# CIN kernel: small-pair work moved later in the step, small weights loaded once and copied across quadrants, and the second-layer weight load moved to another queue in parts

A Trainium2 kernel in raw Bass, reviewed for correctness before it was run.

## The reference

~~~python
import numpy as np
import jax
import jax.numpy as jnp
def _softmax(x, axis=-1):
    return jax.nn.softmax(x, axis=axis)
def _gelu(x):
    return jax.nn.gelu(x, approximate=True)
def _silu(x):
    return jax.nn.silu(x)
def _sigmoid(x):
    return jax.nn.sigmoid(x)
def _layernorm(x, axis=-1, eps=1e-05):
    m = jnp.mean(x, axis=axis, keepdims=True)
    v = jnp.var(x, axis=axis, keepdims=True)
    return (x - m) / jnp.sqrt(v + eps)
def _scatter_add(tgt, idx, src, axis=0):
    return tgt.at[idx].add(src)
def _segment_sum(src, seg, n):
    return jax.ops.segment_sum(src, seg, n)
kernel_name = 'mk_rec_standalone_d1_rec_r8_6adf0b'
def setup_inputs(seed: int=0):
    np.random.seed(seed)
    _w = jnp.asarray
    def _rec_inputs():
        import jax
        import jax.numpy as jnp
        _rk = jax.random.key(seed)
        r_x = -0.000611745 + 1.00059 * jax.random.normal(jax.random.fold_in(_rk, 1), (512, 39, 64), jnp.float32)
        return r_x
    r_x = _rec_inputs()
    def _L0_rec_setup():
        import jax, jax.numpy as jnp
        import numpy as np
        B, M, D = (1024, 39, 64)
        H1, H2 = (128, 128)
        def _cin_forward(x, Ws):
            x0 = x
            h = x
            outs = []
            for W in Ws:
                h = jnp.einsum('bid,bjd,ijh->bhd', x0, h, W)
                outs.append(h)
            out = jnp.concatenate(outs, axis=1)
            return out.sum(axis=-1)
        key = jax.random.key(seed)
        kx, k0, k1 = jax.random.split(key, 3)
        x = jax.random.normal(kx, (B, M, D), dtype=jnp.float32)
        W0 = jax.random.uniform(k0, (M, M, H1), minval=-0.05, maxval=0.05, dtype=jnp.float32)
        W1 = jax.random.uniform(k1, (M, H1, H2), minval=-0.05, maxval=0.05, dtype=jnp.float32)
        return {'x': x, 'W0': W0, 'W1': W1}
    _L0_rec_all = _L0_rec_setup()
    _L0_rec_in = {k: v for k, v in _L0_rec_all.items() if k in ('W0', 'W1')}
    del _L0_rec_all
    return {'r_x': r_x, 'L0_rec_W0': _L0_rec_in['W0'], 'L0_rec_W1': _L0_rec_in['W1']}
def reference(r_x, L0_rec_W0, L0_rec_W1):
    import jax
    import jax.numpy as jnp
    def _L0_rec_ref(x, W0, W1):
        import jax, jax.numpy as jnp
        import numpy as np
        B, M, D = (1024, 39, 64)
        H1, H2 = (128, 128)
        def _cin_forward(x, Ws):
            x0 = x
            h = x
            outs = []
            for W in Ws:
                h = jnp.einsum('bid,bjd,ijh->bhd', x0, h, W)
                outs.append(h)
            out = jnp.concatenate(outs, axis=1)
            return out.sum(axis=-1)
        return _cin_forward(x, (W0, W1))
    y = _L0_rec_ref(r_x, L0_rec_W0, L0_rec_W1)
    return y
_drawn_inputs = setup_inputs
def setup_inputs(seed=0):
    import zlib
    import numpy as np
    out = dict(_drawn_inputs(seed))
    spreads = {}
    factors = {}
    for name, (base, spread) in spreads.items():
        noise = np.random.default_rng([zlib.crc32(name.encode()), seed]).standard_normal(out[name].shape)
        drawn = base * np.exp(spread * noise) if base else spread * noise
        out[name] = jnp.asarray(drawn.astype(out[name].dtype))
    for name, factor in factors.items():
        out[name] = (out[name] * factor).astype(out[name].dtype)
    return out
~~~

## The kernel before

This version passed the check below.

~~~python
from contextlib import ExitStack
import concourse.bass as bass
from concourse import mybir
F32 = mybir.dt.float32
F32R = mybir.dt.float32r
ALU = mybir.AluOpType
PRODUCTS = [(0, 2), (2, 4), (4, 0), (0, 1), (2, 3), (1, 3)]
OFFSETS = [[19, 22, 31, 15, 27], [14, 15, 28, 9, 19], [29, 1, 12, 30, 14]]
EXTRA_START = [0, 0, 13, 13, 26]
THIRD = 13
SMALL_PAIRS = (11, 3, 2)
SMALL_SQUARES = [(24, 15), (11, 2)]
LOAD_GROUPS = [(0, 2), (1, 3), (4,)]
FULL = [0, 1, 2]
SPLIT = [3, 4, 5]
LONE = 5
def pair_places(fields):
    extra = 128 - 3 * fields
    groups = [[((k + offset[r]) % fields, (k + offset[s]) % fields) for r, s in PRODUCTS]
              for offset in OFFSETS for k in range(fields)]
    extras = [[(EXTRA_START[r] + m, EXTRA_START[s] + m) for r, s in PRODUCTS[:LONE]] for m in range(extra)]
    first, thirds, width = SMALL_PAIRS
    small = [((first + m * THIRD + e) % fields, (first + (m + 1) * THIRD + e) % fields)
             for m in range(thirds) for e in range(width)]
    small += [(start + m, start + m) for start, n in SMALL_SQUARES for m in range(n)]
    every = [frozenset(pair) for row in groups + extras for pair in row] + [frozenset(pair) for pair in small]
    assert len(every) == len(set(every)) == fields * (fields + 1) // 2
    return groups, extras, small
def cin_kernel(nc: bass.Bass, x_fields: bass.AP, x_dims: bass.AP, w_groups: bass.AP, w_extras: bass.AP,
               w_small: bass.AP, w1: bass.AP, out: bass.AP):
    P, PAIRS, FIELDS = x_dims.shape
    HID = w1.shape[2]
    DIM = P // 2
    COLS = 2 * PAIRS * DIM
    STEP = 1024
    STEP_B = STEP // DIM
    STEPS = COLS // STEP
    BANK = 512
    SUBS = STEP // BANK
    PAIRS_B = STEP_B // 2
    PER_BANK = PAIRS_B // 2
    ROUND = P // STEP_B
    ROUNDS = STEPS // ROUND
    NT = 5
    EXTRA = P - 3 * FIELDS
    SMALL = w_small.shape[1]
    SMALL_MIXED = SMALL_PAIRS[1] * SMALL_PAIRS[2]
    NS = len(SPLIT)
    TILES = len(FULL) + NS + 1
    GW = 48
    ONES = FIELDS
    PIECE_STEPS = 4
    PIECE_PAIRS = PIECE_STEPS * PAIRS_B
    QUAD = 32
    SQUARE_TILES = [t for t, (r, s) in enumerate(PRODUCTS[:LONE]) if EXTRA_START[r] == EXTRA_START[s]]
    MIXED_TILES = SQUARE_TILES[0]
    assert SQUARE_TILES == list(range(MIXED_TILES, LONE))
    ctx = ExitStack()
    with ctx:
        def sb(name, shape, dt=F32):
            return ctx.enter_context(nc.sbuf_tensor(name, shape, dt))
        def sem(name):
            return ctx.enter_context(nc.semaphore(name))
        operands = sb("operands", [P, 2, NT, STEP])
        small_operands = sb("small_operands", [P, 2, 2, STEP])
        products = sb("products", [P, len(FULL) + 2, STEP])
        full_prod = products[:, 0:len(FULL), :]
        split_prod = products[:, len(FULL):len(FULL) + 2, :]
        split_hi = sb("split_hi", [P, NS, STEP], F32R)
        split_lo = sb("split_lo", [P, NS, STEP], F32R)
        small_prod = sb("small_prod", [P, STEP])
        small_parts = sb("small_parts", [P, 2, STEP], F32R)
        h1 = sb("h1", [P, STEP])
        h1_t = sb("h1_t", [P, PAIRS_B, HID])
        x_turned = sb("x_turned", [P, 2, PIECE_PAIRS, FIELDS])
        x_diag = sb("x_diag", [P, PAIRS_B, 2 * GW])
        gram = sb("gram", [P, FIELDS + 1, P])
        w1_sb = sb("w1_sb", [P, FIELDS, HID])
        w_full = sb("w_full", [P, len(PRODUCTS), HID])
        w_hi = sb("w_hi", [P, NS, HID], F32R)
        w_lo = sb("w_lo", [P, NS, HID], F32R)
        w_small_sum = sb("w_small_sum", [P, HID])
        w_small_parts = sb("w_small_parts", [P, HID], F32R)
        w_back = gram[:, 0:len(PRODUCTS), :]
        w_small_back = gram[:, len(PRODUCTS), :]
        ident = sb("ident", [P, P])
        out_sb = sb("out_sb", [P, 2 * HID])
        def bank(name):
            return ctx.enter_context(nc.psum_tensor(name, [P, BANK], F32))
        acc = [[bank(f"acc{p}{s}") for s in range(SUBS)] for p in range(2)]
        h1_t_ps = bank("h1_t_ps")
        out_ps = bank("out_ps")
        gram_ps = [bank("gram_ps0"), bank("gram_ps1")]
        zeroed = sem("zeroed")
        small_zeroed = sem("small_zeroed")
        ident_zeroed = sem("ident_zeroed")
        ident_ready = sem("ident_ready")
        diag_zeroed = sem("diag_zeroed")
        diag_ready = sem("diag_ready")
        w_loaded = sem("w_loaded")
        w_small_loaded = sem("w_small_loaded")
        w_summed = sem("w_summed")
        w_small_summed = sem("w_small_summed")
        w_hi_ready = sem("w_hi_ready")
        w_lo_ready = sem("w_lo_ready")
        w_small_hi_ready = sem("w_small_hi_ready")
        w_small_lo_ready = sem("w_small_lo_ready")
        w1_loaded = sem("w1_loaded")
        operands_loaded = [[sem(f"operands{''.join(map(str, tiles))}_loaded{p}") for p in range(2)]
                           for tiles in LOAD_GROUPS]
        small_operands_loaded = [sem("small_operands_loaded0"), sem("small_operands_loaded1")]
        first_odd_loaded = sem("first_odd_loaded")
        x_turned_loaded = [sem("x_turned_loaded0"), sem("x_turned_loaded1")]
        full_ready = sem("full_ready")
        split_ready = sem("split_ready")
        hi_ready = sem("hi_ready")
        lo_ready = sem("lo_ready")
        small_ready = sem("small_ready")
        small_hi_ready = sem("small_hi_ready")
        small_lo_ready = sem("small_lo_ready")
        tile_done = sem("tile_done")
        h1_ready = sem("h1_ready")
        x_diag_ready = sem("x_diag_ready")
        h1_transposed = sem("h1_transposed")
        h1_t_ready = sem("h1_t_ready")
        gram_done = sem("gram_done")
        gram_ready = sem("gram_ready")
        round_done = sem("round_done")
        round_copied = sem("round_copied")
        out_stored = sem("out_stored")
        ORDER = [("full", 0), ("split", 0), ("small", 0), ("full", 1), ("split", 1), ("split", 2), ("full", 2)]
        PLACE = {what: n for n, what in enumerate(ORDER)}
        def tiles_through(n, what):
            return n * TILES + PLACE[what] + 1
        def load_group_dmas(tiles):
            return 3 * len(tiles) + sum(EXTRA_START.index(EXTRA_START[r]) == r for r in tiles)
        def loads_through(n, s, dmas):
            return (n - s % 2) * (8 * dmas) + 16 * dmas
        SMALL_DMAS = 2 * (2 + len(SMALL_SQUARES))
        block = ctx.enter_context(nc.Block())
        def load_small(eng, done, n, s):
            c0 = n * STEP
            first, thirds, width = SMALL_PAIRS
            for copy in range(2):
                at = (s % 2) * 2 * QUAD + copy * QUAD
                for side in range(2):
                    row = first + side * THIRD
                    src = x_fields[row:row + thirds * THIRD, bass.ds(c0, STEP)]\
                        .rearrange("(m e) c -> m e c", e=THIRD)[:, 0:width, :]
                    eng.dma_start(small_operands[at:at + SMALL_MIXED, (s // 2) % 2, side, :], src).then_inc(done, 16)
                at += SMALL_MIXED
                for start, rows in SMALL_SQUARES:
                    eng.dma_start(small_operands[at:at + rows, (s // 2) % 2, :, :], rows_for(start, rows, c0, 2))\
                        .then_inc(done, 16)
                    at += rows
        def rows_for(row, rows, c0, times):
            return x_fields[row:row + rows, bass.ds(c0, STEP)].unsqueeze(1).broadcast_to((rows, times, STEP))
        @block.gpsimd
        def _(pool):
            pool.wait_ge(zeroed, 2)
            for dst, way, mixed in ((w_full, 0, LONE), (w_back, 1, MIXED_TILES)):
                pool.dma_start(dst[0:3 * FIELDS, :, :], w_groups[way]).then_inc(w_loaded, 16)
                pool.dma_start(dst[3 * FIELDS:P, 0:mixed, :], w_extras[way, :, 0:mixed, :]).then_inc(w_loaded, 16)
            nc.gpsimd.memset(ident[:, :], 0.0).then_inc(ident_zeroed, 1)
            pool.wait_ge(ident_zeroed, 1)
            nc.gpsimd.affine_select(out=ident[:, :], in_=ident[:, :], compare_op=ALU.not_equal, fill=1.0, base=0,
                                    pattern=[[-1, P]], channel_multiplier=1).then_inc(ident_ready, 1)
            pool.wait_ge(small_zeroed, 3)
            for quad in range(4):
                at = quad * QUAD
                pool.dma_start(w_small_sum[at:at + SMALL, :], w_small[0]).then_inc(w_small_loaded, 16)
                pool.dma_start(w_small_back[at:at + SMALL_MIXED, :], w_small[1, 0:SMALL_MIXED, :])\
                    .then_inc(w_small_loaded, 16)
            load_small(pool, first_odd_loaded, 1, 1)
            nc.gpsimd.memset(x_diag[:, :, :], 0.0).then_inc(diag_zeroed, 1)
            pool.wait_ge(diag_zeroed, 1)
            nc.gpsimd.memset(x_diag[0:DIM, :, ONES:ONES + 1], 1.0).then_inc(diag_ready, 1)
            nc.gpsimd.memset(x_diag[DIM:P, :, GW + ONES:GW + ONES + 1], 1.0).then_inc(diag_ready, 1)
            def load_piece(q, parity):
                pool.dma_start(x_turned[:, parity, :, :],
                               x_dims[:, bass.ds(q * (2 * PIECE_PAIRS) + parity * PIECE_PAIRS, PIECE_PAIRS), :])\
                    .then_inc(x_turned_loaded[parity], 16)
            load_piece(0, 0)
            load_piece(0, 1)
            with pool.Fori(1, ROUNDS) as q:
                for parity in range(2):
                    pool.wait_ge(x_diag_ready, q * (2 * ROUND) + 2 * ((parity + 1) * PIECE_STEPS - ROUND))
                    load_piece(q, parity)
        @block.sync
        def _(sp):
            def load_group(n, s, group):
                if s >= 2:
                    sp.wait_ge(full_ready, (n - 1) * len(FULL))
                done = operands_loaded[group][s % 2]
                c0 = n * STEP
                for r in LOAD_GROUPS[group]:
                    for g in range(3):
                        a = OFFSETS[g][r]
                        sp.dma_start(operands[g * FIELDS:(g + 1) * FIELDS, s % 2, r, :],
                                     x_fields[a:a + FIELDS, bass.ds(c0, STEP)]).then_inc(done, 16)
                    if EXTRA_START.index(EXTRA_START[r]) == r:
                        same = EXTRA_START.count(EXTRA_START[r])
                        sp.dma_start(operands[3 * FIELDS:P, s % 2, r:r + same, :],
                                     rows_for(EXTRA_START[r], EXTRA, c0, same)).then_inc(done, 16)
            def load_step(n, s, small=True):
                for group in range(len(LOAD_GROUPS)):
                    load_group(n, s, group)
                if small:
                    if s >= 3 and s % 2 == 1:
                        sp.wait_ge(small_ready, n - 1)
                    load_small(sp, small_operands_loaded[((s + 1) // 2) % 2], n + 1, s + 1)
            load_group(0, 0, 0)
            load_group(0, 0, 1)
            sp.wait_ge(small_zeroed, 3)
            load_small(sp, small_operands_loaded[0], 0, 0)
            load_group(0, 0, 2)
            load_step(1, 1)
            load_step(2, 2)
            load_step(3, 3)
            sp.dma_start(w1_sb[:, :, :], w1.rearrange("i j h -> j i h")).then_inc(w1_loaded, 16)
            with sp.Fori(0, ROUNDS - 1) as q:
                for s in range(4, ROUND + 4):
                    load_step(q * ROUND + s, s)
            for s in range(4, ROUND):
                load_step((ROUNDS - 1) * ROUND + s, s, small=s < ROUND - 1)
        def small_halves(s):
            even, odd = slice(0, 2 * QUAD), slice(2 * QUAD, P)
            return (even, odd) if s % 2 == 0 else (odd, even)
        @block.vector
        def _(dve):
            nc.vector.memset(w_full[:, :, :], 0.0).then_inc(zeroed, 1)
            nc.vector.memset(w_back, 0.0).then_inc(zeroed, 1)
            nc.vector.memset(w_small_sum[:, :], 0.0).then_inc(small_zeroed, 1)
            nc.vector.memset(w_small_back, 0.0).then_inc(small_zeroed, 1)
            nc.vector.memset(small_operands[:, :, :, :], 0.0).then_inc(small_zeroed, 1)
            def sum_weights():
                dve.wait_ge(w_loaded, 64)
                nc.vector.tensor_tensor(w_full[:, :, :], w_full[:, :, :], w_back, ALU.add).then_inc(w_summed, 1)
                dve.wait_ge(w_small_loaded, 128)
                nc.vector.tensor_tensor(w_small_sum[:, :], w_small_sum[:, :], w_small_back, ALU.add)\
                    .then_inc(w_small_summed, 1)
            def split_weights():
                dve.wait_ge(w_hi_ready, 1)
                nc.vector.tensor_tensor(w_lo[:, :, :], w_full[:, SPLIT[0]:SPLIT[0] + NS, :], w_hi[:, :, :].bitcast(F32),
                                        ALU.subtract).then_inc(w_lo_ready, 1)
                dve.wait_ge(w_small_hi_ready, 1)
                for at in (QUAD, 3 * QUAD):
                    quad = w_small_parts[at:at + QUAD, :]
                    nc.vector.tensor_tensor(quad, w_small_sum[at:at + QUAD, :], quad.bitcast(F32),
                                            ALU.subtract).then_inc(w_small_lo_ready, 1)
            def product(n, s, t):
                r, u = PRODUCTS[t]
                return operands[:, s % 2, r, :], operands[:, s % 2, u, :]
            def full(n, s, j):
                if s >= 1:
                    dve.wait_ge(tile_done, tiles_through(n - 1, ("full", j)))
                a, b = product(n, s, FULL[j])
                nc.vector.tensor_tensor(full_prod[:, j, :], a, b, ALU.mult).then_inc(full_ready, 1)
            def split(n, s, j):
                if s >= 1 or j >= 2:
                    dve.wait_ge(lo_ready, n * NS + max(j - 1, 0))
                a, b = product(n, s, SPLIT[j])
                nc.vector.tensor_tensor(split_prod[:, j % 2, :], a, b, ALU.mult).then_inc(split_ready, 1)
            def low(n, s, j):
                dve.wait_ge(hi_ready, n * NS + j + 1)
                nc.vector.tensor_tensor(split_lo[:, j, :], split_prod[:, j % 2, :], split_hi[:, j, :].bitcast(F32),
                                        ALU.subtract).then_inc(lo_ready, 1)
            def small(n, s):
                if s == 0:
                    dve.wait_ge(first_odd_loaded, 16 * SMALL_DMAS)
                turn = (s // 2) % 2
                dve.wait_ge(small_operands_loaded[turn],
                            (n - s % 4) * (8 * SMALL_DMAS) + 16 * SMALL_DMAS * (1 + turn))
                if s >= 1:
                    dve.wait_ge(small_lo_ready, n)
                nc.vector.tensor_tensor(small_prod[:, :], small_operands[:, (s // 2) % 2, 0, :],
                                        small_operands[:, (s // 2) % 2, 1, :], ALU.mult).then_inc(small_ready, 2)
            def small_low(n, s):
                dve.wait_ge(small_hi_ready, n + 1)
                hi, lo = small_halves(s)
                nc.vector.tensor_tensor(small_parts[lo, s % 2, :], small_prod[hi, :],
                                        small_parts[hi, s % 2, :].bitcast(F32), ALU.subtract).then_inc(small_lo_ready, 1)
            def step(n, s):
                dve.wait_ge(operands_loaded[0][s % 2], loads_through(n, s, load_group_dmas(LOAD_GROUPS[0])))
                full(n, s, 0)
                if s == 0:
                    sum_weights()
                dve.wait_ge(operands_loaded[1][s % 2], loads_through(n, s, load_group_dmas(LOAD_GROUPS[1])))
                split(n, s, 0)
                if s % 2 == 0:
                    small(n, s)
                if s == 0:
                    split_weights()
                low(n, s, 0)
                split(n, s, 1)
                small_low(n, s)
                split(n, s, 2)
                dve.wait_ge(operands_loaded[2][s % 2], loads_through(n, s, load_group_dmas(LOAD_GROUPS[2])))
                full(n, s, 1)
                low(n, s, 1)
                low(n, s, 2)
                full(n, s, 2)
            step(0, 0)
            step(1, 1)
            with dve.Fori(0, ROUNDS - 1) as q:
                for s in range(2, ROUND + 2):
                    step(q * ROUND + s, s)
            for s in range(2, ROUND):
                step((ROUNDS - 1) * ROUND + s, s)
        @block.scalar
        def _(act):
            act.wait_ge(w_summed, 1)
            nc.scalar.copy(w_hi[:, :, :], w_full[:, SPLIT[0]:SPLIT[0] + NS, :]).then_inc(w_hi_ready, 1)
            act.wait_ge(w_small_summed, 1)
            nc.scalar.copy(w_small_parts[:, :], w_small_sum[:, :]).then_inc(w_small_hi_ready, 1)
            def high(n, s, j):
                act.wait_ge(split_ready, n * NS + j + 1)
                if s >= 1:
                    act.wait_ge(tile_done, tiles_through(n - 1, ("split", j)))
                nc.scalar.copy(split_hi[:, j, :], split_prod[:, j % 2, :]).then_inc(hi_ready, 1)
            def take_h1(n, s):
                act.wait_ge(tile_done, n * TILES)
                if s >= 2:
                    act.wait_ge(h1_transposed, 2 * (n - 1))
                for sub in range(SUBS):
                    nc.scalar.copy(h1[:, sub * BANK:(sub + 1) * BANK], acc[(s - 1) % 2][sub][:, :]).then_inc(h1_ready, 1)
            def spread_x(n, s):
                piece, in_piece = divmod((s - 1) % ROUND, PIECE_STEPS)
                if s == 1:
                    act.wait_ge(diag_ready, 2)
                if in_piece == 0:
                    act.wait_ge(x_turned_loaded[piece], (n - s) * (16 // ROUND) + 16 * ((s - 1) // ROUND + 1))
                if s >= 2:
                    act.wait_ge(gram_done, 2 * (n - 1))
                for parity in range(2):
                    lo = parity * DIM
                    nc.scalar.copy(x_diag[lo:lo + DIM, :, parity * GW:parity * GW + FIELDS],
                                   x_turned[lo:lo + DIM, piece, in_piece * PAIRS_B:(in_piece + 1) * PAIRS_B, :])\
                        .then_inc(x_diag_ready, 1)
            def take_h1_t(n, s, half):
                act.wait_ge(h1_transposed, 2 * n - 1 + half)
                nc.scalar.copy(h1_t[:, half * PER_BANK:(half + 1) * PER_BANK, :],
                               h1_t_ps[:, :].rearrange("p (t j) -> p t j", j=HID)).then_inc(h1_t_ready, 1)
            def take_gram(n, s, half):
                act.wait_ge(gram_done, 2 * n - 1 + half)
                b0 = (s - 1) % ROUND * STEP_B + half * PAIRS_B
                src = gram_ps[half][:, 0:PAIRS_B * GW].rearrange("j (b c) -> j b c", c=GW)[:, :, 0:FIELDS + 1]
                dst = gram[:, :, b0:b0 + PAIRS_B].rearrange("j i b -> j b i")
                nc.scalar.copy(dst, src).then_inc(gram_ready, 1)
            def take_round(q):
                act.wait_ge(round_done, q + 1)
                nc.scalar.copy(out_sb[:, :], out_ps[:, 0:2 * HID]).then_inc(round_copied, 1)
                act.wait_ge(round_copied, q + 1)
                act.dma_start(out[bass.ds(q * P, P), :], out_sb[:, :]).then_inc(out_stored, 16)
            def small_high(n, s):
                act.wait_ge(small_ready, n - s % 2 + 2)
                if s >= 2:
                    act.wait_ge(tile_done, tiles_through(n - 2, ("small", 0)))
                hi, _ = small_halves(s)
                nc.scalar.copy(small_parts[hi, s % 2, :], small_prod[hi, :]).then_inc(small_hi_ready, 1)
            def step(n, s, q=None, lag=True, ahead=True):
                if lag:
                    take_h1(n, s)
                    spread_x(n, s)
                    take_h1_t(n, s, 0)
                if ahead:
                    high(n + 1, s + 1, 0)
                    small_high(n + 1, s + 1)
                if lag:
                    take_h1_t(n, s, 1)
                if s == ROUND + 1:
                    take_round(q)
                if ahead:
                    high(n + 1, s + 1, 1)
                if lag:
                    take_gram(n, s, 0)
                if ahead:
                    high(n + 1, s + 1, 2)
                if lag:
                    take_gram(n, s, 1)
                if s == ROUND + 1:
                    act.wait_ge(out_stored, q * 16 + 16)
            step(-1, -1, lag=False)
            step(0, 0, lag=False)
            step(1, 1)
            with act.Fori(0, ROUNDS - 1) as q:
                for s in range(2, ROUND + 2):
                    step(q * ROUND + s, s, q)
            for s in range(2, ROUND + 1):
                step((ROUNDS - 1) * ROUND + s, s, ahead=s < ROUND - 1)
            take_round(ROUNDS - 1)
            act.wait_ge(out_stored, ROUNDS * 16)
        @block.tensor
        def _(pe):
            def add(n, s, what, passes):
                first, last = PLACE[what] == 0, PLACE[what] == TILES - 1
                if first and s >= 2:
                    pe.wait_ge(h1_ready, 2 * (n - 1))
                for p, (w, z) in enumerate(passes):
                    for sub in range(SUBS):
                        done = nc.tensor.matmul(acc[s % 2][sub][:, :], w, z[:, sub * BANK:(sub + 1) * BANK],
                                                start=first and p == 0, stop=last and p == len(passes) - 1)
                done.then_inc(tile_done, 1)
            def full(n, s, j):
                pe.wait_ge(full_ready, n * len(FULL) + j + 1)
                add(n, s, ("full", j), [(w_full[:, FULL[j], :], full_prod[:, j, :])])
            def split(n, s, j):
                pe.wait_ge(lo_ready, n * NS + j + 1)
                hi, lo = split_hi[:, j, :], split_lo[:, j, :]
                add(n, s, ("split", j), [(w_hi[:, j, :], hi), (w_hi[:, j, :], lo), (w_lo[:, j, :], hi)])
            def small(n, s):
                pe.wait_ge(small_lo_ready, n + 1)
                add(n, s, ("small", 0), [(w_small_parts[:, :], small_parts[:, s % 2, :])])
            def turn_h1(n, s, half):
                if half == 0:
                    pe.wait_ge(h1_ready, 2 * n)
                if s >= 2 or half:
                    pe.wait_ge(h1_t_ready, 2 * (n - 1) + half)
                for t in range(PER_BANK):
                    c0 = half * BANK + t * P
                    done = nc.tensor.transpose(h1_t_ps[:, t * P:(t + 1) * P], h1[:, c0:c0 + P], ident[:, :])
                done.then_inc(h1_transposed, 1)
            def sum_gram(n, s, half):
                pe.wait_ge(h1_t_ready, 2 * n - 1 + half)
                pe.wait_ge(x_diag_ready, 2 * n)
                if s >= 2:
                    pe.wait_ge(gram_ready, 2 * (n - 1) - 1 + half)
                for t in range(PER_BANK):
                    pair = half * PER_BANK + t
                    done = nc.tensor.matmul(gram_ps[half][:, t * 2 * GW:(t + 1) * 2 * GW], h1_t[:, pair, :],
                                            x_diag[:, pair, :], start=True, stop=True)
                done.then_inc(gram_done, 1)
            def end_round(n):
                pe.wait_ge(gram_ready, 2 * n)
                nc.tensor.transpose(out_ps[:, 0:HID], gram[:, ONES, :], ident[:, :])
                for i in range(FIELDS):
                    done = nc.tensor.matmul(out_ps[:, HID:2 * HID], gram[:, i, :], w1_sb[:, i, :],
                                            start=i == 0, stop=i == FIELDS - 1)
                done.then_inc(round_done, 1)
            def step(n, s):
                lag = s >= 1
                if s == 0:
                    pe.wait_ge(w_summed, 1)
                full(n, s, 0)
                if s == 0:
                    pe.wait_ge(w_lo_ready, 1)
                split(n, s, 0)
                if lag:
                    turn_h1(n, s, 0)
                if s == 0:
                    pe.wait_ge(w_small_lo_ready, 2)
                small(n, s)
                if s == ROUND + 1:
                    end_round(n - 1)
                full(n, s, 1)
                if lag:
                    turn_h1(n, s, 1)
                split(n, s, 1)
                if lag:
                    sum_gram(n, s, 0)
                split(n, s, 2)
                if lag:
                    sum_gram(n, s, 1)
                full(n, s, 2)
            step(0, 0)
            pe.wait_ge(ident_ready, 1)
            step(1, 1)
            pe.wait_ge(w1_loaded, 16)
            with pe.Fori(0, ROUNDS - 1) as q:
                for s in range(2, ROUND + 2):
                    step(q * ROUND + s, s)
                pe.wait_ge(round_copied, q + 1)
            for s in range(2, ROUND):
                step((ROUNDS - 1) * ROUND + s, s)
            for half in range(2):
                turn_h1(STEPS, ROUND, half)
            for half in range(2):
                sum_gram(STEPS, ROUND, half)
            end_round(STEPS)
def kernel(r_x, L0_rec_W0, L0_rec_W1):
    import numpy as _np
    import concourse.bacc as _bacc
    from concourse import mybir as _mybir
    from concourse.bass_utils import run_bass_kernel_spmd as _run
    x, w0, w1 = (_np.asarray(a) for a in (r_x, L0_rec_W0, L0_rec_W1))
    batch, fields, dim = x.shape
    by_field = x.transpose(1, 0, 2).reshape(fields, batch * dim)
    groups, extras, small = (_np.array(pairs) for pairs in pair_places(fields))
    def both_ways(pairs):
        return _np.stack([w0[pairs[..., 0], pairs[..., 1]], w0[pairs[..., 1], pairs[..., 0]]])
    laid_out = (("x_fields", _np.concatenate([by_field, by_field])),
                ("x_dims", x.reshape(batch // 2, 2, fields, dim).transpose(1, 3, 0, 2).reshape(2 * dim, batch // 2, fields)),
                ("w_groups", both_ways(groups)), ("w_extras", both_ways(extras)), ("w_small", both_ways(small)),
                ("w1", w1))
    nc = _bacc.Bacc("TRN2", target_bir_lowering=False, num_devices=1)
    arrays, args = {}, []
    for name, a in laid_out:
        a = _np.ascontiguousarray(a)
        arrays[f"in_{name}"] = a
        args.append(nc.dram_tensor(f"in_{name}", a.shape, _mybir.dt.from_np(a.dtype), kind="ExternalInput").ap())
    out_shape = (batch, w0.shape[2] + w1.shape[2])
    args.append(nc.dram_tensor("out", out_shape, _mybir.dt.float32, kind="ExternalOutput").ap())
    cin_kernel(nc, *args)
    r = _run(nc, [arrays], core_ids=[0])
    return r.results[0]["out"]
~~~

## The change

The change shortens start-up and smooths each step. The small-pair weights are loaded once into 32 partitions and spread to the four quadrants by ScalarE and VectorE, instead of being loaded four times. The small-pair product, its high and low parts and its matmul move behind the first two split tiles on every engine. The load of `w1` leaves the sync queue and goes to the Pool queue in three parts, spaced by `x_diag_ready`, so that it does not crowd the operand loads of the first steps; the sync loop now starts at step 3.

~~~diff
--- before.py
+++ after.py
@@ -51,8 +51,10 @@
     ONES = FIELDS
     PIECE_STEPS = 4
     PIECE_PAIRS = PIECE_STEPS * PAIRS_B
     QUAD = 32
+    W1_PARTS = 3
+    assert FIELDS % W1_PARTS == 0
     SQUARE_TILES = [t for t, (r, s) in enumerate(PRODUCTS[:LONE]) if EXTRA_START[r] == EXTRA_START[s]]
     MIXED_TILES = SQUARE_TILES[0]
     assert SQUARE_TILES == list(range(MIXED_TILES, LONE))
     ctx = ExitStack()
@@ -78,12 +80,12 @@
         w1_sb = sb("w1_sb", [P, FIELDS, HID])
         w_full = sb("w_full", [P, len(PRODUCTS), HID])
         w_hi = sb("w_hi", [P, NS, HID], F32R)
         w_lo = sb("w_lo", [P, NS, HID], F32R)
-        w_small_sum = sb("w_small_sum", [P, HID])
+        w_small_sum = sb("w_small_sum", [QUAD, HID])
         w_small_parts = sb("w_small_parts", [P, HID], F32R)
         w_back = gram[:, 0:len(PRODUCTS), :]
-        w_small_back = gram[:, len(PRODUCTS), :]
+        w_small_back = gram[0:QUAD, len(PRODUCTS), :]
         ident = sb("ident", [P, P])
         out_sb = sb("out_sb", [P, 2 * HID])
         def bank(name):
             return ctx.enter_context(nc.psum_tensor(name, [P, BANK], F32))
@@ -127,9 +129,9 @@
         gram_ready = sem("gram_ready")
         round_done = sem("round_done")
         round_copied = sem("round_copied")
         out_stored = sem("out_stored")
-        ORDER = [("full", 0), ("split", 0), ("small", 0), ("full", 1), ("split", 1), ("split", 2), ("full", 2)]
+        ORDER = [("full", 0), ("split", 0), ("full", 1), ("split", 1), ("small", 0), ("split", 2), ("full", 2)]
         PLACE = {what: n for n, what in enumerate(ORDER)}
         def tiles_through(n, what):
             return n * TILES + PLACE[what] + 1
         def load_group_dmas(tiles):
@@ -165,13 +167,10 @@
             pool.wait_ge(ident_zeroed, 1)
             nc.gpsimd.affine_select(out=ident[:, :], in_=ident[:, :], compare_op=ALU.not_equal, fill=1.0, base=0,
                                     pattern=[[-1, P]], channel_multiplier=1).then_inc(ident_ready, 1)
             pool.wait_ge(small_zeroed, 3)
-            for quad in range(4):
-                at = quad * QUAD
-                pool.dma_start(w_small_sum[at:at + SMALL, :], w_small[0]).then_inc(w_small_loaded, 16)
-                pool.dma_start(w_small_back[at:at + SMALL_MIXED, :], w_small[1, 0:SMALL_MIXED, :])\
-                    .then_inc(w_small_loaded, 16)
+            pool.dma_start(w_small_sum[0:SMALL, :], w_small[0]).then_inc(w_small_loaded, 16)
+            pool.dma_start(w_small_back[0:SMALL_MIXED, :], w_small[1, 0:SMALL_MIXED, :]).then_inc(w_small_loaded, 16)
             load_small(pool, first_odd_loaded, 1, 1)
             nc.gpsimd.memset(x_diag[:, :, :], 0.0).then_inc(diag_zeroed, 1)
             pool.wait_ge(diag_zeroed, 1)
             nc.gpsimd.memset(x_diag[0:DIM, :, ONES:ONES + 1], 1.0).then_inc(diag_ready, 1)
@@ -181,8 +180,14 @@
                                x_dims[:, bass.ds(q * (2 * PIECE_PAIRS) + parity * PIECE_PAIRS, PIECE_PAIRS), :])\
                     .then_inc(x_turned_loaded[parity], 16)
             load_piece(0, 0)
             load_piece(0, 1)
+            for part in range(W1_PARTS):
+                if part:
+                    pool.wait_ge(x_diag_ready, 4 * part)
+                i0 = part * (FIELDS // W1_PARTS)
+                pool.dma_start(w1_sb[:, i0:i0 + FIELDS // W1_PARTS, :],
+                               w1[i0:i0 + FIELDS // W1_PARTS].rearrange("i j h -> j i h")).then_inc(w1_loaded, 16)
             with pool.Fori(1, ROUNDS) as q:
                 for parity in range(2):
                     pool.wait_ge(x_diag_ready, q * (2 * ROUND) + 2 * ((parity + 1) * PIECE_STEPS - ROUND))
                     load_piece(q, parity)
@@ -215,14 +220,12 @@
             load_small(sp, small_operands_loaded[0], 0, 0)
             load_group(0, 0, 2)
             load_step(1, 1)
             load_step(2, 2)
-            load_step(3, 3)
-            sp.dma_start(w1_sb[:, :, :], w1.rearrange("i j h -> j i h")).then_inc(w1_loaded, 16)
             with sp.Fori(0, ROUNDS - 1) as q:
-                for s in range(4, ROUND + 4):
+                for s in range(3, ROUND + 3):
                     load_step(q * ROUND + s, s)
-            for s in range(4, ROUND):
+            for s in range(3, ROUND):
                 load_step((ROUNDS - 1) * ROUND + s, s, small=s < ROUND - 1)
         def small_halves(s):
             even, odd = slice(0, 2 * QUAD), slice(2 * QUAD, P)
             return (even, odd) if s % 2 == 0 else (odd, even)
@@ -235,20 +238,20 @@
             nc.vector.memset(small_operands[:, :, :, :], 0.0).then_inc(small_zeroed, 1)
             def sum_weights():
                 dve.wait_ge(w_loaded, 64)
                 nc.vector.tensor_tensor(w_full[:, :, :], w_full[:, :, :], w_back, ALU.add).then_inc(w_summed, 1)
-                dve.wait_ge(w_small_loaded, 128)
+                dve.wait_ge(w_small_loaded, 32)
                 nc.vector.tensor_tensor(w_small_sum[:, :], w_small_sum[:, :], w_small_back, ALU.add)\
                     .then_inc(w_small_summed, 1)
             def split_weights():
                 dve.wait_ge(w_hi_ready, 1)
                 nc.vector.tensor_tensor(w_lo[:, :, :], w_full[:, SPLIT[0]:SPLIT[0] + NS, :], w_hi[:, :, :].bitcast(F32),
                                         ALU.subtract).then_inc(w_lo_ready, 1)
-                dve.wait_ge(w_small_hi_ready, 1)
+                dve.wait_ge(w_small_hi_ready, 2)
                 for at in (QUAD, 3 * QUAD):
-                    quad = w_small_parts[at:at + QUAD, :]
-                    nc.vector.tensor_tensor(quad, w_small_sum[at:at + QUAD, :], quad.bitcast(F32),
-                                            ALU.subtract).then_inc(w_small_lo_ready, 1)
+                    nc.vector.tensor_tensor(w_small_parts[at:at + QUAD, :], w_small_sum[:, :],
+                                            w_small_parts[0:QUAD, :].bitcast(F32), ALU.subtract)\
+                        .then_inc(w_small_lo_ready, 1)
             def product(n, s, t):
                 r, u = PRODUCTS[t]
                 return operands[:, s % 2, r, :], operands[:, s % 2, u, :]
             def full(n, s, j):
@@ -286,20 +289,23 @@
                 if s == 0:
                     sum_weights()
                 dve.wait_ge(operands_loaded[1][s % 2], loads_through(n, s, load_group_dmas(LOAD_GROUPS[1])))
                 split(n, s, 0)
-                if s % 2 == 0:
-                    small(n, s)
+                split(n, s, 1)
                 if s == 0:
                     split_weights()
                 low(n, s, 0)
-                split(n, s, 1)
-                small_low(n, s)
-                split(n, s, 2)
                 dve.wait_ge(operands_loaded[2][s % 2], loads_through(n, s, load_group_dmas(LOAD_GROUPS[2])))
                 full(n, s, 1)
+                split(n, s, 2)
                 low(n, s, 1)
-                low(n, s, 2)
+                if s % 2 == 0:
+                    small(n, s)
+                    low(n, s, 2)
+                    small_low(n, s)
+                else:
+                    small_low(n, s)
+                    low(n, s, 2)
                 full(n, s, 2)
             step(0, 0)
             step(1, 1)
             with dve.Fori(0, ROUNDS - 1) as q:
@@ -311,9 +317,10 @@
         def _(act):
             act.wait_ge(w_summed, 1)
             nc.scalar.copy(w_hi[:, :, :], w_full[:, SPLIT[0]:SPLIT[0] + NS, :]).then_inc(w_hi_ready, 1)
             act.wait_ge(w_small_summed, 1)
-            nc.scalar.copy(w_small_parts[:, :], w_small_sum[:, :]).then_inc(w_small_hi_ready, 1)
+            for at in (0, 2 * QUAD):
+                nc.scalar.copy(w_small_parts[at:at + QUAD, :], w_small_sum[:, :]).then_inc(w_small_hi_ready, 1)
             def high(n, s, j):
                 act.wait_ge(split_ready, n * NS + j + 1)
                 if s >= 1:
                     act.wait_ge(tile_done, tiles_through(n - 1, ("split", j)))
@@ -364,9 +371,8 @@
                     spread_x(n, s)
                     take_h1_t(n, s, 0)
                 if ahead:
                     high(n + 1, s + 1, 0)
-                    small_high(n + 1, s + 1)
                 if lag:
                     take_h1_t(n, s, 1)
                 if s == ROUND + 1:
                     take_round(q)
@@ -377,8 +383,10 @@
                 if ahead:
                     high(n + 1, s + 1, 2)
                 if lag:
                     take_gram(n, s, 1)
+                if ahead:
+                    small_high(n + 1, s + 1)
                 if s == ROUND + 1:
                     act.wait_ge(out_stored, q * 16 + 16)
             step(-1, -1, lag=False)
             step(0, 0, lag=False)
@@ -446,17 +454,17 @@
                     pe.wait_ge(w_lo_ready, 1)
                 split(n, s, 0)
                 if lag:
                     turn_h1(n, s, 0)
+                full(n, s, 1)
+                if s == ROUND + 1:
+                    end_round(n - 1)
+                if lag:
+                    turn_h1(n, s, 1)
+                split(n, s, 1)
                 if s == 0:
                     pe.wait_ge(w_small_lo_ready, 2)
                 small(n, s)
-                if s == ROUND + 1:
-                    end_round(n - 1)
-                full(n, s, 1)
-                if lag:
-                    turn_h1(n, s, 1)
-                split(n, s, 1)
                 if lag:
                     sum_gram(n, s, 0)
                 split(n, s, 2)
                 if lag:
@@ -464,9 +472,9 @@
                 full(n, s, 2)
             step(0, 0)
             pe.wait_ge(ident_ready, 1)
             step(1, 1)
-            pe.wait_ge(w1_loaded, 16)
+            pe.wait_ge(w1_loaded, 16 * W1_PARTS)
             with pe.Fori(0, ROUNDS - 1) as q:
                 for s in range(2, ROUND + 2):
                     step(q * ROUND + s, s)
                 pe.wait_ge(round_copied, q + 1)
~~~

## The check

The check is the build for the chip, then a run in the instruction-level simulator with its race detector on. The run must end, and the outputs must be finite and agree with the reference within bounds. The ways it can end:

A. it passes
B. a data race: two accesses to the same memory (SBUF, PSUM or DRAM) that nothing orders, a PSUM bank conflict among them
C. a semaphore race: a wait that different increments can meet, or an increment or clear that is not ordered with a wait and can change what the wait sees
D. deadlock or hang: instructions wait on each other for ever, whether the build finds the cycle, the simulator stops, or the run times out
E. NaN or inf turns up in an output or on the way
F. wrong values: finite, but they differ from the reference by more than the check allows
G. a read of memory that was never written or still holds another tile's data, or an access out of bounds
H. the build refuses the kernel: no space, an operand or instruction that the hardware rules do not allow, or a check of the builder such as low-precision accumulation
I. the chip stops the program with an error

## The review, before the run

**Least trusted: the paced load of `w1` against the wait in TensorE.** The Pool queue issues part 0 at once, then runs `pool.wait_ge(x_diag_ready, 4 * part)` before parts 1 and 2, so it waits for 4 and then 8. Only ScalarE's `spread_x` raises `x_diag_ready`, by 2 per step from step 1 on. The value 4 needs `spread_x` of step 2, and 8 needs that of step 4.

TensorE runs `step(0, 0)` and `step(1, 1)`, then `pe.wait_ge(w1_loaded, 16 * W1_PARTS)`, which is 48, before its loop. All three parts must therefore land before TensorE begins step 2.

The state at that point works out as follows.
- After TensorE's step 1, `tile_done` = 14, `h1_transposed` = 2 and `gram_done` = 2.
- ScalarE finishes `step(1, 1)`. Its `high(2, 2, j)` needs `tile_done` of at most 13, and `small_high(2, 2)` needs `small_ready` 4, which VectorE reaches in step 2.
- ScalarE enters step 2. `take_h1` needs `tile_done` 14 and `h1_transposed` 2, and `spread_x` needs `gram_done` 2. All are met, so `x_diag_ready` becomes 4 and part 1 is issued.
- `take_h1_t(2, 2, 0)` then waits for `h1_transposed` 3. Only TensorE's `turn_h1(2, 2, 0)`, inside step 2, provides it.
- TensorE waits for `w1_loaded` 48 and the value stops at 32. Pool waits for `x_diag_ready` 8 and the value stops at 4.

The cycle TensorE → Pool → ScalarE → TensorE has no other exit. VectorE stops in step 3 at `full`, which needs `tile_done` 15, and the sync queue stops behind `full_ready`. The first real use of `w1_sb` is `end_round` at s = 9. A wait placed there would have worked; the old load on the sync queue depended on nothing beyond step 1's products.

**Small weights.** `w_small_sum` is [32, HID], zeroed whole, with 23 rows loaded. Two DMAs give 32, matching `wait_ge(w_small_loaded, 32)`. ScalarE writes quadrants 0 and 2 and raises `w_small_hi_ready` to 2. VectorE waits for 2 and writes quadrants 1 and 3 from inputs that both start at partition 0. TensorE waits for `w_small_lo_ready` 2. All 128 rows are written and ordered, with the same values as before.

**Tile order.** TensorE issues full0, split0, full1, split1, small, split2, full2, exactly `ORDER`. `PLACE` therefore gives correct `tiles_through` values, with start on the first and stop on the last.

**VectorE order.** `split` 2 waits for `lo_ready` 3n+1, and `low` 0 is already issued. `full` 1 follows the wait for load group 2. `full` 2 stays last, so `wait_ge(full_ready, (n - 1) * len(FULL))` still covers every operand read of step n-2.

**`small_prod` and `small_parts`.** `small` waits for `small_lo_ready` n, which covers both earlier readers. `small_high` waits for the matmul of step n-2, and `small_low` waits for `small_high`. With `small_high` last on ScalarE, neither VectorE branch forms a cycle.

**Sync loop.** Steps 0 to 2 come first, then 3 to 26 in three trips, then 27 to 31. Odd steps wait for `small_ready` n-1, which is 2 at step 3, as needed. The `small_operands_loaded` counts stay 128, 256, 384 and 512 for steps 0, 2, 4 and 6.

**Round end.** `end_round` comes after `turn_h1` half 0 and before half 1, consistent with ScalarE's `take_round`.

**Shapes and rules.** 39 divides by 3, the slices of `w1` match `w1_sb`, and cross-quadrant starts are multiples of 32. Numerics are unchanged apart from the order in which the tiles are added.

Chances: A 2%, B 1%, C 1%, D 94%, E 0%, F 0.5%, G 0.5%, H 1%, I 0%.

Forecast: D

## The result

The version deadlocked.

~~~text
DeadlockException: Deadlock detected!
simulate(): machine quiescent with 7 timeline(s) still parked — deadlock:
  core 0 I-1298: parked on SemWait { wait: SyncWait { sync_type: semaphore, id: 133, ant_name: Some("tile_done"), wait_mode: sem_ge_reg, wait_value: None, wait_reg: Some("DVE_tmp_1295") }, receive_overhead_ns: 7 }
  core 0 I-1301: parked on DeviceAcquire { device: Engine { engine: DVE, component: WAIT_STAGE }, role: OTHER, parts: DeviceParts { mask: 65535, mode: 0 } }
  core 0 I-1855: parked on SemWait { wait: SyncWait { sync_type: semaphore, id: 136, ant_name: Some("h1_transposed"), wait_mode: sem_ge_reg, wait_value: None, wait_reg: Some("Activation_tmp_1852") }, receive_overhead_ns: 8 }
  core 0 I-2547: parked on SemWait { wait: SyncWait { sync_type: semaphore, id: 114, ant_name: Some("w1_loaded"), wait_mode: sem_ge_imm, wait_value: Some(48), wait_reg: None }, receive_overhead_ns: 12 }
  core 0 I-3679: parked on SemWait { wait: SyncWait { sync_type: semaphore, id: 126, ant_name: Some("full_ready"), wait_mode: sem_ge_reg, wait_value: None, wait_reg: Some("SP_tmp_411") }, receive_overhead_ns: 0 }
  core 0 I-3799: parked on DeviceAcquire { device: Engine { engine: Activation, component: WAIT_STAGE }, role: OTHER, parts: DeviceParts { mask: 65535, mode: 0 } }
  core 0 I-83: parked on SemWait { wait: SyncWait { sync_type: semaphore, id: 135, ant_name: Some("x_diag_ready"), wait_mode: sem_ge_imm, wait_value: Some(8), wait_reg: None }, receive_overhead_ns: 8 }
  Core 0: ACT waits for PE, PE waits for PL, PL waits for ACT.
  The program has branches, so an instruction said to be still to come may never run.
  Core 0: ACT is stuck at I-1855 (TensorCopy, kernel.py:349): h1_transposed (Sem136) is 2 and must be >= 3. PE I-2581 (Matmult, kernel.py:429) would add 1, but comes 17 instructions after I-2547, where PE is stuck; 29 more instructions would add to it.
  Core 0: PE is stuck at I-2547 (RegisterMove, just after kernel.py:409): w1_loaded (Sem114) is 32 and must be >= 48. PL I-83 (DMACopy, kernel.py:188) would add 16, but PL is stuck at it.
  Core 0: PL is stuck at I-83 (DMACopy, kernel.py:188): x_diag_ready (Sem135) is 4 and must be >= 8. ACT I-1848 (TensorCopy, kernel.py:344) adds 1 on each pass of its loop, and ACT is stuck in that loop at I-1855; 29 more instructions would add to it.
  Core 0: SP is stuck at I-3679 (FusedRegOps, just before kernel.py:204): full_ready (Sem126) is 9 and must be >= 12. DVE I-1242 (TensorTensor, kernel.py:261) adds 1 on each pass of its loop, and DVE is stuck in that loop at I-1298; 41 more instructions would add to it.
[cut]
~~~

## The repair

A later version passed the same check. Against the failing version:

~~~diff
--- before.py
+++ after.py
@@ -439,6 +439,7 @@
                                             x_diag[:, pair, :], start=True, stop=True)
                 done.then_inc(gram_done, 1)
             def end_round(n):
+                pe.wait_ge(w1_loaded, 16 * W1_PARTS)
                 pe.wait_ge(gram_ready, 2 * n)
                 nc.tensor.transpose(out_ps[:, 0:HID], gram[:, ONES, :], ident[:, :])
                 for i in range(FIELDS):
@@ -473,7 +474,6 @@
             step(0, 0)
             pe.wait_ge(ident_ready, 1)
             step(1, 1)
-            pe.wait_ge(w1_loaded, 16 * W1_PARTS)
             with pe.Fori(0, ROUNDS - 1) as q:
                 for s in range(2, ROUND + 2):
                     step(q * ROUND + s, s)
~~~

## Which parts matter

Each of these was run through the same check:

- only the part of the repair at lines 442 to 442 (from `pe.wait_ge(gram_ready, 2 * n)`) of the failing version: deadlocked, as before
- only the part of the repair at lines 476 to 476 (from `pe.wait_ge(w1_loaded, 16 * W1_PARTS)`) of the failing version: failed with a data race ("RaceCondition: Single-core race (core 0) / READ(w1_sb) without proper synchronization with prior op WRITE(w1_sb) that updates w1_loaded to 16, but this READ only waited on w1_loaded >= 0. The prior op is SDMA packets on SWDGE queue 0 (qPoolDynamic) engines 0,1,2,3,4,5,6,7,8,9,10,11,12,13,14,15 (#16 on engine 0). / Prior Instruction I-79 :  PL DMACopy out=[dt.float32@w1_sb_set:[[4992, 128], [128, 13], [1, 128]]] in=[dt.float32@in_w1_set:[[128, 128], [16384, 13], [1, 128]]] queue=qPoolDynamic mode=Copy oob_is_err=True cce_op=AluOpType.bypass single_packet=")

## Why

**The lines.** The load of `w1` moved to the Pool queue in three parts, each adding 16 to `w1_loaded`. Parts 1 and 2 stand behind `pool.wait_ge(x_diag_ready, 4 * part)`, which is 4 and then 8. TensorE kept its wait in its old place, with a larger count: `pe.wait_ge(w1_loaded, 16 * W1_PARTS)`, which is 48. That demands all three parts before TensorE starts the loop.

**Code order on the three engines.**
- TensorE: `step(0, 0)`, `step(1, 1)`, the wait for 48, then the loop, whose first trip begins with `step` at s = 2. The transposes of `turn_h1` for s = 2 come after the wait.
- Pool: part 0, the wait for 4, part 1, the wait for 8, part 2.
- ScalarE: in each lagging step `take_h1`, then `spread_x`, then `take_h1_t(n, s, 0)`. `spread_x` adds 2 to `x_diag_ready` per step from s = 1. So 8 is reached only in `spread_x` of step 4, which lies after `take_h1_t` of steps 2 and 3.

**The arithmetic.** After step 1 TensorE has raised `tile_done` to 14, `h1_transposed` to 2 and `gram_done` to 2. ScalarE can therefore run `take_h1` and `spread_x` of step 2, and `x_diag_ready` becomes 4. Pool issues part 1, and `w1_loaded` becomes 32.

ScalarE then reaches `take_h1_t` of step 2, which needs `h1_transposed` 2·2 − 1 + 0 = 3. TensorE would supply that after its wait. TensorE needs 48 and has 32. Pool needs 8 and has 4. The tool reports the same values: "h1_transposed (Sem136) is 2 and must be >= 3", "w1_loaded (Sem114) is 32 and must be >= 48" and "x_diag_ready (Sem135) is 4 and must be >= 8".

The other two engines are followers. VectorE has finished three steps (`full_ready` is 9), and the `full` of tile 0 in step 3 needs `tile_done` 15. The sync queue waits for `full_ready` 12, which is the wait of step 5.

**The repair.** It has two halves.
- Deleting the wait before the loop breaks the cycle. TensorE can enter step 2, so ScalarE goes on to step 4 and releases part 2.
- Adding the same wait at the head of `end_round` keeps the matmuls that read `w1_sb` behind the load.

The first `end_round` is called at s = `ROUND + 1` = 9. Its other wait, `pe.wait_ge(gram_ready, 2 * n)`, already asks for ScalarE's work of step 8, so the release in step 4 lies earlier on the same path. No new cycle appears. On later rounds the count stays at 48 and the wait passes at once.

The partial runs show that both halves are needed. With the added wait alone the kernel deadlocked as before, because the early wait was still there. With the deletion alone, the detector reported a read of `w1_sb` that "only waited on w1_loaded >= 0". The two together are a cure and do not merely silence the check.

**Lines with no part in it.** The smaller `w_small_sum`, the copies across quadrants, the new `ORDER`, the moved `small`, `small_low` and `small_high`, and the sync loop from step 3 are untouched by the repair, which passes with them.

**Not settled.** Issuing all three parts unpaced with the early wait kept should also break the cycle; not run. What the new order gains in time is not shown. The VectorE wait value is not printed; 15 is counted from the code.

## On a chip

The fault would hang the chip too: three engines' instruction streams wait on semaphores that can rise only after later instructions of one another. The Trainium skill's page "Debugging Trainium Hangs" lists an unsatisfiable set of semaphore waits among the causes of a hang, and the code supplies the cycle; no run on hardware is shown.

## The review in hindsight

The review was right. The deciding step was turning the waits into values for particular steps: 8 on `x_diag_ready` means `spread_x` of step 4, while the wait for 48 stands before TensorE's step 2. It then followed ScalarE into step 2 up to `take_h1_t`, found `h1_transposed` short by one, and closed the cycle TensorE → Pool → ScalarE → TensorE.

The tool printed the same three semaphores with the same counts: 32 against 48, 4 against 8, and 2 against 3. The review also placed the followers correctly, with VectorE at a `tile_done` wait and the sync queue behind `full_ready`. Its remark that a wait at `end_round` "would have worked" is the repair that passed.

It also set the old load beside the new one: on the sync queue the load hung on nothing later than the products of step 1, so the early TensorE wait was harmless there. No real flaw shows.

## What to carry to other kernels

When a load moves to another queue and gains a pacing wait, find the earliest wait for its completion and check that the paced event needs nothing that comes after that wait in the waiting engine's code. Turn both into step numbers: here the last part of the load was released in ScalarE's step 4 and demanded before TensorE's step 2. If the consumer's wait moves to the first real use, make the same check there, and do not simply delete the early one: the deletion alone gave a data race on `w1_sb`.
